# A change to a kernel

A Trainium2 kernel in Tile. Each change is traced through the code before it is run; then its result is given, and at the end why.

## The inputs

From the reference program:

~~~python
kernel_name = 'mk_sandwich_d1_jaxref_r2_b403cd'
_drawn_inputs = setup_inputs
def setup_inputs(seed: int=0):
    np.random.seed(seed)
    _w = jnp.asarray
    def _L0_attn_setup():
        import jax, jax.numpy as jnp
        import numpy as np
        H = 16
        W = 64
        NEG = -1000000000.0
        def _neighborhood(t, nb):
            tp = jnp.pad(t, ((0, 0), (W, W), (0, 0), (0, 0)))
            idx = jnp.arange(nb)[:, None] * W + jnp.arange(3 * W)[None, :]
            return tp[:, idx]
        key = jax.random.key(seed)
        k0, k1, k2 = jax.random.split(key, 3)
        B, N, C = (2, 2048, 512)
        x = jax.random.normal(k0, (B, N, C), dtype=jnp.float32)
        w_qkv = jax.random.normal(k1, (C, 3 * C), dtype=jnp.float32) * 0.02
        w_out = jax.random.normal(k2, (C, C), dtype=jnp.float32) * 0.02
        b_out = jnp.zeros((C,), dtype=jnp.float32)
        return {'x': x, 'w_qkv': w_qkv, 'w_out': w_out, 'b_out': b_out}
    _L0_attn_in = _L0_attn_setup()
    def _L0_ffn_setup():
        import jax, jax.numpy as jnp
        import numpy as np
        B, N, D = (4, 1024, 512)
        SPARSITY = 0.01
        key = jax.random.key(seed)
        k1, k2, k3 = jax.random.split(key, 3)
        x = jax.random.normal(k1, (B, N, D), dtype=jnp.float32)
        spatial = jax.random.normal(k2, (D, D), dtype=jnp.float32) * 0.02
        freq = jnp.fft.fft(spatial, axis=-1)
        k = int(D * SPARSITY)
        mag = jnp.abs(freq)
        kth = jax.lax.top_k(mag, k)[0][:, -1:]
        w_sparse = jnp.where(mag >= kth, freq, 0.0 + 0j)
        bias = jax.random.normal(k3, (D,), dtype=jnp.float32) * 0.01
        return {'x': x, 'w_freq_real': jnp.real(w_sparse).astype(jnp.float32), 'w_freq_imag': jnp.imag(w_sparse).astype(jnp.float32), 'bias': bias}
    _L0_ffn_in = _L0_ffn_setup()
    _d = {'L0_attn_x': _L0_attn_in['x'], 'L0_attn_w_qkv': _L0_attn_in['w_qkv'], 'L0_attn_w_out': _L0_attn_in['w_out'], 'L0_attn_b_out': _L0_attn_in['b_out'], 'L0_ffn_w_freq_real': _L0_ffn_in['w_freq_real'], 'L0_ffn_w_freq_imag': _L0_ffn_in['w_freq_imag'], 'L0_ffn_bias': _L0_ffn_in['bias']}
    _x0 = _d['L0_attn_x']
    _d['L0_attn_x'] = jax.random.normal(jax.random.fold_in(jax.random.key(seed), 1), (2, 8192, 512), dtype=_x0.dtype)
    del _x0
    return _d
def setup_inputs(seed=0):
    import zlib
    import numpy as np
    out = dict(_drawn_inputs(seed))
    spreads = {'L0_attn_b_out': (0.0, 0.1)}
    factors = {'L0_ffn_bias': 8.0}
    for name, (base, spread) in spreads.items():
        noise = np.random.default_rng([zlib.crc32(name.encode()), seed]).standard_normal(out[name].shape)
        drawn = base * np.exp(spread * noise) if base else spread * noise
        out[name] = jnp.asarray(drawn.astype(out[name].dtype))
    for name, factor in factors.items():
        out[name] = (out[name] * factor).astype(out[name].dtype)
    return out
~~~

## The kernel

This version passes the check below.

~~~python
import math
from collections import defaultdict
from contextlib import ExitStack
import numpy as np
import concourse.bass as bass
import concourse.tile as tile
from concourse import mybir
from concourse.masks import make_identity
from concourse._compat import with_exitstack
F32 = mybir.dt.float32
F32R = mybir.dt.float32r
AF = mybir.ActivationFunctionType
ALU = mybir.AluOpType
AX = mybir.AxisListType
P = 128
H = 16
W = 64
HALF = W // 2
EPS = 1e-5
MASKED = -1e30
LOWEST = -3e38
TB = 512
NB = TB // P
WIN = P + W
ROWS = 100
@with_exitstack
def kernel_body(
    ctx: ExitStack,
    tc: tile.TileContext,
    x: bass.AP,
    w_qkv: bass.AP,
    w_out: bass.AP,
    b_out: bass.AP,
    w_real: bass.AP,
    w_imag: bass.AP,
    f_bias: bass.AP,
    dft: bass.AP,
    masks: bass.AP,
    spread: bass.AP,
    fold: bass.AP,
    out: bass.AP,
):
    nc = tc.nc
    B, N, C = x.shape
    DH = C // H
    KC = C // P
    R = P // DH
    NCHUNK = N // TB
    NG = N // W
    SCALE = DH**-0.5
    K0 = NG
    KW = NG + TB + W
    const = ctx.enter_context(tc.tile_pool(name="const", bufs=1))
    dram = ctx.enter_context(tc.tile_pool(name="dram", bufs=1, space=bass.MemoryType.DRAM))
    ident = const.tile([P, P], F32, name="ident")
    make_identity(nc, ident)
    identr = const.tile([P, P], F32R, name="identr")
    nc.vector.tensor_copy(identr, ident)
    neghalf = const.tile([P, NB], F32, name="neghalf")
    nc.gpsimd.memset(neghalf, -0.5)
    qkd = [[dram.tile([4, P, N], F32, name=f"qkd_{b}_{c}") for c in range(KC)] for b in range(B)]
    kgd = [dram.tile([KC, 2, P, NG], F32, name=f"kgd_{b}") for b in range(B)]
    vd = [dram.tile([N, C], F32, name=f"vd_{b}") for b in range(B)]
    attd = [dram.tile([KC, P, N], F32, name=f"attd_{b}") for b in range(B)]
    wfd = dram.tile([C, C], F32, name="wfd")
    def passes(ps, pairs):
        terms = []
        for (wh, wl), (mh, ml) in pairs:
            terms += [(wh, mh), (wh, ml), (wl, mh)]
        for i, (w, m) in enumerate(terms):
            nc.tensor.matmul(ps, w, m, start=(i == 0), stop=(i == len(terms) - 1))
    def mean_rstd(pool, mv, n, name):
        r = pool.tile([P, NB], F32, tag="rstd", name=f"rstd_{name}", bufs=6)
        nc.gpsimd.tensor_scalar_add(r[:, :n], mv[:, :, 1], EPS)
        nc.gpsimd.tensor_tensor(r[:, :n], r[:, :n], neghalf[:, :n], ALU.pow)
        return r
    def stats(pool, mv, src, name):
        bs = pool.tile([P, 6], F32, tag="bs", name=f"bs_{name}", bufs=4)
        nc.vector.bn_stats(bs, src)
        nc.vector.bn_aggr(mv, bs)
    order = [(b, n) for b in range(B) for n in range(NCHUNK)]
    with ExitStack() as cx:
        wp = cx.enter_context(tc.tile_pool(name="wp", bufs=1))
        ld = cx.enter_context(tc.tile_pool(name="ld", bufs=2))
        ps_t = cx.enter_context(tc.tile_pool(name="ps_t", bufs=2, space=bass.MemoryType.PSUM))
        ps_m = cx.enter_context(tc.tile_pool(name="ps_m", bufs=6, space=bass.MemoryType.PSUM))
        wh = wp.tile([P, KC, 3 * C], F32R, name="wh")
        wl = wp.tile([P, KC, 3 * C], F32R, name="wl")
        xs = {}
        def load_x(k):
            if k < len(order):
                b, n = order[k]
                t = ld.tile([P, NB, C], F32, tag="x", name=f"x_{k}")
                nc.sync.dma_start(
                    out=t, in_=x[b, n * TB : (n + 1) * TB, :].rearrange("(j p) c -> p j c", p=P)
                )
                xs[k] = t
        with tc.tile_pool(name="setup", bufs=1) as sp:
            def split_of(src, shape, name, tag=None, bufs=1):
                hi = sp.tile(shape, F32R, tag=f"{tag or name}h", name=f"{name}_h", bufs=bufs)
                lo = sp.tile(shape, F32R, tag=f"{tag or name}l", name=f"{name}_l", bufs=bufs)
                nc.scalar.copy(hi, src)
                nc.vector.tensor_tensor(lo, src, hi, ALU.subtract)
                return hi, lo
            def loaded(src, name):
                hi = sp.tile([P, KC, C], F32R, name=f"{name}_h")
                lo = sp.tile([P, KC, C], F32R, name=f"{name}_l")
                for kc in range(KC):
                    t = sp.tile([P, C], F32, tag="raw", name=f"{name}_{kc}", bufs=4)
                    nc.sync.dma_start(out=t, in_=src[kc * P : (kc + 1) * P, :])
                    nc.scalar.copy(hi[:, kc], t)
                    nc.vector.tensor_tensor(lo[:, kc], t, hi[:, kc], ALU.subtract)
                return hi, lo
            wr = loaded(w_real, "wr")
            cs = loaded(dft[0], "cs")
            wi = loaded(w_imag, "wi")
            sn = loaded(dft[1], "sn")
            load_x(0)
            for kc in range(KC):
                for i in range(3):
                    cols = slice(i * C, (i + 1) * C)
                    t = sp.tile([P, C], F32, tag="raw", name=f"w_{kc}_{i}", bufs=4)
                    nc.sync.dma_start(out=t, in_=w_qkv[kc * P : (kc + 1) * P, cols])
                    nc.scalar.copy(wh[:, kc, cols], t)
                    nc.vector.tensor_tensor(wl[:, kc, cols], t, wh[:, kc, cols], ALU.subtract)
            load_x(1)
            def product(ps, terms):
                passes(
                    ps,
                    [
                        ((a[0][:, k, cols], a[1][:, k, cols]), (f[0][:, k], f[1][:, k]))
                        for a, f, cols in terms
                        for k in range(KC)
                    ],
                )
            aT = [sp.tile([P, KC, C], F32R, name=f"aT_{i}") for i in range(2)]
            bT = [sp.tile([P, KC, C], F32R, name=f"bT_{i}") for i in range(2)]
            for oc in range(KC):
                cols = slice(oc * P, (oc + 1) * P)
                pa = ps_m.tile([P, C], F32, tag="mm", name=f"pa_{oc}")
                product(pa, [(wr, cs, cols), (wi, sn, cols)])
                nc.scalar.copy(aT[0][:, oc], pa)
                nc.vector.tensor_tensor(aT[1][:, oc], pa, aT[0][:, oc], ALU.subtract)
                pb = ps_m.tile([P, C], F32, tag="mm", name=f"pb_{oc}")
                product(pb, [(wi, cs, cols)])
                pc = ps_m.tile([P, C], F32, tag="mm", name=f"pc_{oc}")
                product(pc, [(wr, sn, cols)])
                b1 = sp.tile([P, C], F32, tag="raw", name=f"b1_{oc}", bufs=4)
                nc.scalar.copy(b1, pb)
                b2 = sp.tile([P, C], F32, tag="raw", name=f"b2_{oc}", bufs=4)
                nc.vector.tensor_tensor(b2, pc, b1, ALU.subtract)
                nc.scalar.copy(bT[0][:, oc], b2)
                nc.vector.tensor_tensor(bT[1][:, oc], b2, bT[0][:, oc], ALU.subtract)
            for dc in range(KC):
                cols = slice(dc * P, (dc + 1) * P)
                pm = ps_m.tile([P, C], F32, tag="mm", name=f"pm_{dc}")
                product(pm, [(aT, cs, cols), (bT, sn, cols)])
                m = sp.tile([P, C], F32, tag="raw", name=f"m_{dc}", bufs=4)
                nc.scalar.mul(m, pm, 1.0 / C)
                nc.sync.dma_start(out=wfd[dc * P : (dc + 1) * P, :], in_=m)
        wk = cx.enter_context(tc.tile_pool(name="wk", bufs=2))
        xT = {}
        kgs = {}
        def prepare(k):
            st = {}
            def norm():
                mv = wk.tile([P, NB, 2], F32, tag="mv", name=f"mv_{k}")
                for j in range(NB):
                    stats(wk, mv[:, j, :], xs[k][:, j, :], f"x{k}_{j}")
                st["mv"], st["r"] = mv, mean_rstd(wk, mv, NB, f"x{k}")
                xT[k] = [wk.tile([P, KC, TB], F32R, tag=f"xT{i}", name=f"xT{i}_{k}") for i in range(2)]
            def trans(j):
                xn = wk.tile([P, C], F32, tag="xn", name=f"xn_{k}_{j}")
                nc.vector.tensor_scalar(
                    xn, xs[k][:, j, :], st["mv"][:, j, 0:1], st["r"][:, j : j + 1], ALU.subtract, ALU.mult
                )
                pt = ps_t.tile([P, KC, P], F32, tag="t", name=f"pt_{k}_{j}")
                for kc in range(KC):
                    nc.tensor.transpose(pt[:, kc, :], xn[:, kc * P : (kc + 1) * P], ident)
                hi, lo = (t[:, :, j * P : (j + 1) * P] for t in xT[k])
                nc.scalar.copy(hi, pt)
                nc.vector.tensor_tensor(lo, pt, hi, ALU.subtract)
                if j == NB - 1:
                    load_x(k + 2)
            return [norm] + [lambda j=j: trans(j) for j in range(NB)]
        def project(k, c, st, is_k):
            b, n = order[k]
            hi, lo = xT[k]
            pp = ps_m.tile([P, TB], F32, tag="mm", name=f"pp_{k}_{c}_{is_k}")
            cols = slice(is_k * C + c * P, is_k * C + (c + 1) * P)
            passes(pp, [((wh[:, kc, cols], wl[:, kc, cols]), (hi[:, kc], lo[:, kc])) for kc in range(KC)])
            nc.scalar.copy(st[:, 2 * is_k], pp)
            nc.vector.tensor_tensor(st[:, 2 * is_k + 1], pp, st[:, 2 * is_k], ALU.subtract)
            if is_k:
                G = TB // W
                nc.gpsimd.tensor_copy(kgs[b][:, c, :, n * G : (n + 1) * G], st[:, 2:4, ::W])
                nc.sync.dma_start(
                    out=qkd[b][c][:, :, n * TB : (n + 1) * TB].rearrange("i p t -> p i t"),
                    in_=st.bitcast(F32),
                )
        def values(k, j, vs):
            hi, lo = xT[k]
            toks = slice(j * P, (j + 1) * P)
            pv = ps_m.tile([P, C], F32, tag="mm", name=f"pv_{k}_{j}")
            passes(
                pv,
                [((hi[:, kc, toks], lo[:, kc, toks]), (wh[:, kc, 2 * C :], wl[:, kc, 2 * C :])) for kc in range(KC)],
            )
            if j % 2:
                nc.vector.tensor_copy(vs[:, j], pv)
            else:
                nc.scalar.copy(vs[:, j], pv)
        for st in prepare(0):
            st()
        for k, (b, n) in enumerate(order):
            if n == 0:
                kgs[b] = wk.tile([P, KC, 2, NG], F32R, tag="kgs", name=f"kgs_{b}")
            todo = prepare(k + 1) if k + 1 < len(order) else []
            for c in range(KC):
                st = wk.tile([P, 4, TB], F32R, tag="qk", name=f"qk_{k}_{c}", bufs=3)
                project(k, c, st, 0)
                if todo:
                    todo.pop(0)()
                project(k, c, st, 1)
            vs = wk.tile([P, NB, C], F32, tag="v", name=f"v_{k}")
            for j in range(NB):
                values(k, j, vs)
                if todo:
                    todo.pop(0)()
            nc.sync.dma_start(
                out=vd[b][n * TB : (n + 1) * TB, :].rearrange("(j p) c -> p j c", p=P), in_=vs
            )
            if n == NCHUNK - 1:
                nc.sync.dma_start(
                    out=kgd[b].rearrange("c i p g -> p c i g"), in_=kgs[b].bitcast(F32)
                )
    with ExitStack() as cx:
        kp = cx.enter_context(tc.tile_pool(name="kp", bufs=1))
        wk = cx.enter_context(tc.tile_pool(name="wk2", bufs=2))
        ps_s = cx.enter_context(tc.tile_pool(name="ps_s", bufs=2, space=bass.MemoryType.PSUM))
        ps_p = cx.enter_context(tc.tile_pool(name="ps_p", bufs=3, space=bass.MemoryType.PSUM))
        ps_n = cx.enter_context(tc.tile_pool(name="ps_n", bufs=2, space=bass.MemoryType.PSUM))
        ps_d = cx.enter_context(tc.tile_pool(name="ps_d", bufs=1, space=bass.MemoryType.PSUM))
        mask = kp.tile([P, 3, WIN], F32, name="mask")
        nc.sync.dma_start(out=mask, in_=masks.rearrange("v q k -> q v k"))
        bsel = kp.tile([2 * 8 * R, 8, P], F32R, name="bsel")
        ks = [kp.tile([ROWS, R, KW], F32R, name=f"ks_{c}") for c in range(KC)]
        t = wk.tile([2 * 8 * R, 8, P], F32, tag="ptg", name="spread_f", bufs=4)
        nc.sync.dma_start(out=t, in_=spread.rearrange("j k m -> k j m"))
        nc.vector.tensor_copy(bsel, t)
        t = wk.tile([ROWS, KW], F32, tag="ptl", name="fold_f", bufs=4)
        nc.sync.dma_start(out=t[96:ROWS, :], in_=fold)
        for c in range(KC):
            nc.vector.tensor_copy(
                ks[c][96:ROWS], t[96:ROWS, :].unsqueeze(1).to_broadcast([ROWS - 96, R, KW])
            )
        ones = kp.tile([P, 8, DH], F32, name="ones")
        nc.gpsimd.memset(ones, 0.0)
        for j in range(8):
            nc.gpsimd.memset(ones[:, j, j : j + 1], 1.0)
        units = [(b, n, c) for b in range(B) for n in range(NCHUNK) for c in range(KC)]
        QS, MX, PT, VT, NUM, DEN, VG, RR = {}, {}, {}, {}, {}, {}, {}, {}
        def heads(ap):
            return ap.rearrange("(r d) t -> d r t", d=DH)
        def load_unit(u):
            if not 0 <= u < len(units):
                return
            b, n, c = units[u]
            qs = wk.tile([ROWS, R, TB], F32R, tag="qs", name=f"qs_{u}", bufs=4)
            QS[u] = qs
            lo, hi = n * TB - HALF, (n + 1) * TB + HALF
            a, z = max(lo, 0), min(hi, N)
            if a > lo:
                nc.gpsimd.memset(ks[c][0:96, :, K0 : K0 + a - lo].bitcast(F32), 0.0)
            if z < hi:
                nc.gpsimd.memset(ks[c][0:96, :, K0 + z - lo : KW].bitcast(F32), 0.0)
            for g, (q, k) in enumerate([(0, 2), (0, 3), (1, 2)]):
                rows = slice(g * DH, (g + 1) * DH)
                nc.sync.dma_start(
                    out=qs[rows].bitcast(F32), in_=heads(qkd[b][c][q, :, n * TB : (n + 1) * TB])
                )
                nc.sync.dma_start(
                    out=ks[c][rows, :, K0 + a - lo : K0 + z - lo].bitcast(F32),
                    in_=heads(qkd[b][c][k, :, a:z]),
                )
                if n == 0:
                    nc.sync.dma_start(
                        out=ks[c][rows, :, 0:NG].bitcast(F32), in_=heads(kgd[b][c, k - 2])
                    )
        def load_values(b, n):
            vt = wk.tile([P, NB, C], F32, tag="vt", name=f"vt_{b}_{n}")
            vh = wk.tile([W, C], F32, tag="vh", name=f"vh_{b}_{n}")
            t0 = n * TB
            if n == 0:
                nc.gpsimd.memset(vh[0:HALF], 0.0)
                nc.sync.dma_start(out=vh[HALF:W], in_=vd[b][0:HALF, :])
            else:
                nc.sync.dma_start(out=vh, in_=vd[b][t0 - HALF : t0 + HALF, :])
            whole = NB if n < NCHUNK - 1 else NB - 1
            nc.sync.dma_start(
                out=vt[:, 0:whole],
                in_=vd[b][t0 + HALF : t0 + HALF + whole * P, :].rearrange("(m p) c -> p m c", p=P),
            )
            if whole < NB:
                nc.gpsimd.memset(vt[P - HALF :, whole], 0.0)
                nc.sync.dma_start(out=vt[0 : P - HALF, whole], in_=vd[b][t0 + HALF + whole * P :, :])
            if n == 0:
                VG[b] = wk.tile([NG, C], F32, tag="vg", name=f"vg_{b}")
                nc.sync.dma_start(out=VG[b], in_=vd[b].rearrange("(g w) c -> g w c", w=W)[:, 0, :])
            VT[b, n] = (vt, vh)
        def scores(u, i):
            b, n, c = units[u]
            j, r = divmod(i, R)
            if i == 0:
                MX[u] = wk.tile([P, NB, 2, R], F32, tag="mx", name=f"mx_{u}", bufs=3)
            mx = MX[u]
            qs = QS[u]
            ps = ps_s.tile([P, 2, WIN], F32, tag="s", name=f"s_{u}_{i}")
            k = ks[c][0:96, r, :]
            both = bass.AP(tensor=k.tensor, offset=k.offset, ap=[k.ap[0], [K0 + j * P, 2], [1, WIN]])
            nc.tensor.matmul(ps, qs[0:96, r, j * P : (j + 1) * P], both, start=True, stop=True)
            nc.vector.tensor_reduce(mx[:, j, 0, r : r + 1], ps[:, 0, 0:NG], AX.X, ALU.max)
            variant = 0 if n == 0 and j == 0 else 2 if n == NCHUNK - 1 and j == NB - 1 else 1
            junk = wk.tile([P, WIN], F32, tag="junk", name=f"junk_{u}_{i}")
            nc.vector.tensor_tensor_reduce(
                junk, ps[:, 1, :], mask[:, variant, :], 1.0, LOWEST, ALU.add, ALU.max, mx[:, j, 1, r : r + 1]
            )
        def negate(u):
            mx = MX.pop(u)
            mm = wk.tile([P, NB, 2, 2 * R], F32R, tag="mm", name=f"mm_{u}")
            flat = mx.rearrange("p j g r -> p j (g r)")
            nc.vector.tensor_scalar_mul(mm[:, :, 0], flat, -1.0)
            nc.vector.scalar_tensor_tensor(mm[:, :, 1], flat, -1.0, mm[:, :, 0], ALU.mult, ALU.subtract)
            MX[u] = mm
        def maxima(u):
            mm = MX.pop(u)
            pm = ps_s.tile([4 * R, NB, P], F32, tag="s", name=f"pm_{u}")
            for j in range(NB):
                nc.tensor.matmul(
                    pm[:, j], mm[:, j].rearrange("p i k -> p (i k)"), identr, start=True, stop=True
                )
            mr = wk.tile([4 * R, TB], F32R, tag="mr", name=f"mr_{u}")
            nc.scalar.copy(mr, pm.rearrange("k j q -> k (j q)"))
            md = dram.tile([4 * R, TB], F32, tag="md", name=f"md_{u}", bufs=3)
            nc.sync.dma_start(out=md, in_=mr.bitcast(F32))
            nc.sync.dma_start(
                out=QS[u][96:ROWS].bitcast(F32), in_=md.rearrange("(k r) t -> k r t", r=R)
            )
        def exp_pieces(u):
            b, n, c = units[u]
            qs = QS[u]
            pieces = []
            PT[u] = []
            def key_block(ps, r, lo, m, q0, w):
                nc.tensor.matmul(
                    ps, ks[c][0:ROWS, r, lo : lo + m], qs[0:ROWS, r, q0 : q0 + w], start=True, stop=True
                )
            for pair in range(R // 2):
                t = {}
                def start(t=t, pair=pair):
                    t["g"] = wk.tile([NG, 2, TB], F32, tag="ptg", name=f"ptg_{u}_{pair}", bufs=4)
                    t["l"] = wk.tile([P, 2, 4 * WIN], F32, tag="ptl", name=f"ptl_{u}_{pair}", bufs=4)
                    PT[u].append((t["g"], t["l"]))
                def glob(i, t=t, pair=pair):
                    if i == 0:
                        start(t, pair)
                    r = 2 * pair + i
                    ps = ps_p.tile([P, TB], F32, tag="p", name=f"pg_{u}_{r}")
                    key_block(ps[0:NG], r, 0, NG, 0, TB)
                    nc.scalar.activation(t["g"][:, i], ps[0:NG], AF.Exp, scale=SCALE)
                def first(i, t=t, pair=pair):
                    r = 2 * pair + i
                    ps = ps_p.tile([P, TB], F32, tag="p", name=f"pa_{u}_{r}")
                    key_block(ps[:, 0:WIN], r, K0 + W, P, 0, WIN)
                    key_block(ps[:, WIN : 2 * WIN], r, K0 + W + P, P, P, WIN)
                    key_block(ps[:, 2 * WIN :], r, K0 + W + 3 * P, P, 3 * P, P)
                    nc.scalar.activation(t["l"][:, i, 0 : 2 * WIN], ps[:, 0 : 2 * WIN], AF.Exp, scale=SCALE)
                    nc.scalar.activation(
                        t["l"][:, i, 3 * WIN : 3 * WIN + P], ps[:, 2 * WIN :], AF.Exp, scale=SCALE
                    )
                def second(t=t, pair=pair):
                    ps = ps_p.tile([P, TB], F32, tag="p", name=f"pb_{u}_{pair}")
                    for i in range(2):
                        r = 2 * pair + i
                        key_block(ps[:, i * WIN : (i + 1) * WIN], r, K0 + W + 2 * P, P, 2 * P, WIN)
                    for i in range(2):
                        r = 2 * pair + i
                        key_block(ps[0:W, 2 * WIN + i * W : 2 * WIN + (i + 1) * W], r, K0, W, 0, W)
                    pl = t["l"]
                    nc.scalar.activation(
                        pl[:, :, 2 * WIN : 3 * WIN],
                        ps[:, 0 : 2 * WIN].rearrange("p (i w) -> p i w", i=2),
                        AF.Exp,
                        scale=SCALE,
                    )
                    nc.scalar.activation(
                        pl[0:W, :, 3 * WIN + P :],
                        ps[0:W, 2 * WIN :].rearrange("p (i w) -> p i w", i=2),
                        AF.Exp,
                        scale=SCALE,
                    )
                    low = pl.rearrange("p i (m w) -> p (i m) w", w=WIN)[:, :, 0:P]
                    nc.gpsimd.affine_select(
                        low, low, [[0, 8], [1, P]], ALU.is_ge, 0.0, base=-1, channel_multiplier=-1
                    )
                    for i in range(2):
                        high = pl[:, i, 0 : 3 * WIN].rearrange("p (m w) -> p m w", w=WIN)[:, :, W:]
                        nc.gpsimd.affine_select(
                            high, high, [[0, 3], [-1, P]], ALU.is_ge, 0.0, base=0, channel_multiplier=1
                        )
                    tail = pl[:, :, 3 * WIN + W : 3 * WIN + P]
                    nc.gpsimd.affine_select(
                        tail, tail, [[0, 2], [-1, W]], ALU.is_ge, 0.0, base=0, channel_multiplier=1
                    )
                    half = pl[0:W, :, 3 * WIN + P :]
                    nc.gpsimd.affine_select(
                        half, half, [[0, 2], [-1, W]], ALU.is_ge, 0.0, base=0, channel_multiplier=1
                    )
                    if n == 0:
                        nc.gpsimd.memset(pl[0:HALF, :, 3 * WIN + P :], 0.0)
                    if n == NCHUNK - 1:
                        nc.gpsimd.memset(pl[P - HALF :, :, 3 * WIN : 3 * WIN + P], 0.0)
                pieces += [lambda f=glob: f(0), lambda f=first: f(0), lambda f=glob: f(1), lambda f=first: f(1), second]
            return pieces
        def value_pieces(u):
            b, n, c = units[u]
            vt, vh = VT[b, n]
            vg = VG[b]
            NUM[u] = wk.tile([P, 2, TB], F32, tag="num", name=f"num_{u}", bufs=8)
            if c == 0:
                DEN[b, n] = ps_d.tile([P, TB], F32, tag="d", name=f"den_{b}_{n}")
            den = DEN[b, n]
            acc = {}
            def each(fn):
                for r in range(R):
                    g, l = PT[u][r // 2]
                    fn(r, slice(r * DH, (r + 1) * DH), slice((c * R + r) * DH, (c * R + r + 1) * DH), g[:, r % 2], l[:, r % 2])
            def add(ps, rows, q0, w, lhsT, rhs, start):
                nc.tensor.matmul(
                    ps[rows, q0 : q0 + w],
                    lhsT,
                    rhs,
                    start=start,
                    stop=True,
                    skip_group_check=True,
                )
            def num_g():
                acc["g"] = ps_n.tile([P, TB], F32, tag="n", name=f"ng_{u}")
                each(lambda r, rows, cols, g, l: add(acc["g"], rows, 0, TB, vg[:, cols], g, True))
                nc.scalar.copy(NUM[u][:, 0], acc["g"])
            def den_g():
                each(lambda r, rows, cols, g, l: add(den, rows, 0, TB, ones[0:NG, 2 * c], g, c == 0))
            blocks = [(3 * WIN + P, W, 0, W)] + [
                (m * WIN, P, m * P, WIN if m < NB - 1 else P) for m in range(NB)
            ]
            def local(which, is_num):
                if is_num and 0 in which:
                    acc["l"] = ps_n.tile([P, TB], F32, tag="n", name=f"nl_{u}")
                ps = acc["l"] if is_num else den
                for i in which:
                    at, keys, q0, w = blocks[i]
                    v = vh if i == 0 else vt[:, i - 1]
                    each(
                        lambda r, rows, cols, g, l: add(
                            ps,
                            rows,
                            q0,
                            w,
                            v[:, cols] if is_num else ones[0:keys, 2 * c + 1],
                            l[0:keys, at : at + w],
                            is_num and i == 0,
                        )
                    )
                if is_num and len(blocks) - 1 in which:
                    nc.scalar.copy(NUM[u][:, 1], acc["l"])
            def last():
                local((3, 4), False)
                PT.pop(u)
                if c == KC - 1:
                    denominators(b, n)
            return [
                num_g,
                lambda: local((0, 1, 2), True),
                lambda: local((3, 4), True),
                den_g,
                lambda: local((0, 1, 2), False),
                last,
            ]
        def denominators(b, n):
            ds = wk.tile([P, TB], F32, tag="ds", name=f"ds_{b}_{n}")
            nc.scalar.copy(ds, DEN.pop((b, n)))
            dd = dram.tile([R * 8, TB], F32, tag="dd", name=f"dd_{b}_{n}", bufs=2)
            for r in range(R):
                nc.sync.dma_start(out=dd[r * 8 : (r + 1) * 8, :], in_=ds[r * DH : r * DH + 8, :])
            dc = wk.tile([P, R * 8 * TB // P], F32, tag="dc", name=f"dc_{b}_{n}")
            nc.sync.dma_start(out=dc, in_=dd.rearrange("k (a t) -> (k a) t", t=dc.shape[1]))
            RR[b, n] = dc
        def reciprocals(b, n):
            dc = RR.pop((b, n))
            rc = wk.tile(list(dc.shape), F32, tag="rc", name=f"rc_{b}_{n}")
            nc.vector.reciprocal(rc, dc)
            rs = wk.tile([P, 2, dc.shape[1]], F32R, tag="rs", name=f"rs_{b}_{n}")
            nc.vector.tensor_copy(rs[:, 0], rc)
            nc.vector.tensor_tensor(rs[:, 1], rc, rs[:, 0], ALU.subtract)
            rd = dram.tile([2, R * 8, TB], F32, tag="rd", name=f"rd_{b}_{n}", bufs=2)
            nc.sync.dma_start(
                out=rd.rearrange("i k (a t) -> (k a) i t", t=dc.shape[1]), in_=rs.bitcast(F32)
            )
            rr = wk.tile([2 * R * 8, TB], F32R, tag="rr", name=f"rr_{b}_{n}")
            nc.sync.dma_start(out=rr.bitcast(F32), in_=rd.rearrange("i k t -> (i k) t"))
            RR[b, n] = rr
        def combine(u):
            b, n, c = units[u]
            num = NUM.pop(u)
            for g in range(2):
                ps = ps_p.tile([P, TB], F32, tag="p", name=f"pr_{u}_{g}")
                nc.tensor.matmul(ps, bsel[:, 2 * c + g], RR[b, n], start=True, stop=True)
                nc.vector.tensor_tensor(num[:, g], ps, num[:, g], ALU.mult)
            att = wk.tile([P, TB], F32, tag="att", name=f"att_{u}")
            nc.gpsimd.tensor_tensor(att, num[:, 0], num[:, 1], ALU.add)
            nc.sync.dma_start(out=attd[b][c, :, n * TB : (n + 1) * TB], in_=att)
        later = defaultdict(list)
        NU = len(units)
        STEPS = R * NB
        PUT = [0, 1, 3, 4, 6, 8, 9, 11, 12, 14]
        PUT_V = [2, 4, 6, 9, 11, 14]
        load_unit(0)
        for s in range(-2, NU + 5):
            ex = exp_pieces(s) if 0 <= s < NU else []
            va = value_pieces(s - 1) if 0 <= s - 1 < NU else []
            for i in range(STEPS):
                for fn in later.pop((s, i), []):
                    fn()
                if i == 1 and 0 <= s + 1 < NU:
                    maxima(s + 1)
                if i == 4:
                    load_unit(s + 3)
                if i == 8 and 0 <= s + 1 < NU and units[s + 1][2] == 0:
                    load_values(*units[s + 1][:2])
                if 0 <= s + 2 < NU:
                    scores(s + 2, i)
                    if i == STEPS - 1:
                        negate(s + 2)
                if ex and i in PUT:
                    ex[PUT.index(i)]()
                if va and i in PUT_V:
                    va[PUT_V.index(i)]()
            if va and units[s - 1][2] == KC - 1:
                b, n, _ = units[s - 1]
                later[s + 1, 7].append(lambda b=b, n=n: reciprocals(b, n))
                for c in range(KC):
                    later[s + 2 + c // 2, 5 + 8 * (c % 2)].append(
                        lambda u=s - 1 - (KC - 1) + c: combine(u)
                    )
    with ExitStack() as cx:
        kp = cx.enter_context(tc.tile_pool(name="kp3", bufs=1))
        ld = cx.enter_context(tc.tile_pool(name="ld3", bufs=2))
        wk = cx.enter_context(tc.tile_pool(name="wk3", bufs=2))
        ps_o = cx.enter_context(tc.tile_pool(name="ps_o", bufs=3, space=bass.MemoryType.PSUM))
        ps_t = cx.enter_context(tc.tile_pool(name="ps_t3", bufs=2, space=bass.MemoryType.PSUM))
        ps_f = cx.enter_context(tc.tile_pool(name="ps_f", bufs=3, space=bass.MemoryType.PSUM))
        at, xs = {}, {}
        def load_chunk(k):
            if k >= len(order):
                return
            b, n = order[k]
            toks = slice(n * TB, (n + 1) * TB)
            t = ld.tile([P, KC, TB], F32, tag="att", name=f"att_{k}")
            nc.sync.dma_start(out=t, in_=attd[b][:, :, toks].rearrange("c p t -> p c t"))
            at[k] = t
            xs[k] = ld.tile([P, NB, C], F32, tag="x", name=f"x3_{k}", bufs=3)
            nc.sync.dma_start(out=xs[k], in_=x[b, toks, :].rearrange("(j p) c -> p j c", p=P))
        load_chunk(0)
        bo = kp.tile([P, C], F32, name="bo")
        bf = kp.tile([P, C], F32, name="bf")
        nc.sync.dma_start(out=bo, in_=b_out.partition_broadcast(P))
        nc.sync.dma_start(out=bf, in_=f_bias.partition_broadcast(P))
        def weights(src, name):
            hi = kp.tile([P, KC, C], F32R, name=f"{name}_h")
            lo = kp.tile([P, KC, C], F32R, name=f"{name}_l")
            t = kp.tile([P, KC, C], F32, name=f"{name}_f")
            nc.sync.dma_start(out=t, in_=src.rearrange("(k p) c -> p k c", p=P))
            nc.scalar.copy(hi, t)
            nc.vector.tensor_tensor(lo, t, hi, ALU.subtract)
            return hi, lo
        wo = weights(w_out, "wo")
        wf = weights(wfd, "wf")
        load_chunk(1)
        def split_att(k):
            hi = wk.tile([P, KC, TB], F32R, tag="ah", name=f"ah_{k}")
            lo = wk.tile([P, KC, TB], F32R, tag="al", name=f"al_{k}")
            t = at.pop(k)
            for c in range(KC):
                nc.scalar.copy(hi[:, c], t[:, c])
                nc.gpsimd.tensor_tensor(lo[:, c], t[:, c], hi[:, c], ALU.subtract)
            at[k] = (hi, lo)
        def add_normalized(ps, bias, res, name):
            t = wk.tile([P, C], F32, tag="t", name=f"t_{name}", bufs=3)
            nc.vector.tensor_tensor(t, ps, bias, ALU.add)
            mv = wk.tile([P, 1, 2], F32, tag="mv", name=f"mv_{name}", bufs=6)
            stats(wk, mv[:, 0, :], t, name)
            r = mean_rstd(wk, mv, 1, name)
            sh = wk.tile([P, 1], F32, tag="sh", name=f"sh_{name}", bufs=6)
            nc.gpsimd.tensor_tensor(sh, mv[:, 0, 0:1], r[:, 0:1], ALU.mult)
            nc.gpsimd.tensor_scalar_mul(sh, sh, -1.0)
            nc.scalar.activation(t, t, AF.Identity, bias=sh, scale=r[:, 0:1])
            nc.gpsimd.tensor_tensor(res, res, t, ALU.add)
        def steps_of(k, j):
            b, n = order[k]
            name = f"{k}_{j}"
            st = {}
            def project():
                if j == 0:
                    split_att(k)
                    load_chunk(k + 2)
                hi, lo = at[k]
                toks = slice(j * P, (j + 1) * P)
                ps = ps_o.tile([P, C], F32, tag="o", name=f"po_{name}")
                passes(ps, [((hi[:, c, toks], lo[:, c, toks]), (wo[0][:, c], wo[1][:, c])) for c in range(KC)])
                xt = xs[k][:, j, :]
                add_normalized(ps, bo, xt, f"a{name}")
                mv = wk.tile([P, 1, 2], F32, tag="mv", name=f"mvf_{name}", bufs=6)
                stats(wk, mv[:, 0, :], xt, f"f{name}")
                r = mean_rstd(wk, mv, 1, f"f{name}")
                st["xn"] = wk.tile([P, C], F32, tag="xn", name=f"xn3_{name}", bufs=4)
                nc.vector.tensor_scalar(st["xn"], xt, mv[:, 0, 0:1], r[:, 0:1], ALU.subtract, ALU.mult)
            def trans():
                pt = ps_t.tile([P, KC, P], F32, tag="t", name=f"pt3_{name}")
                for kc in range(KC):
                    nc.tensor.transpose(pt[:, kc, :], st["xn"][:, kc * P : (kc + 1) * P], ident)
                hi = wk.tile([P, KC, P], F32R, tag="xh", name=f"xh_{name}")
                lo = wk.tile([P, KC, P], F32R, tag="xl", name=f"xl_{name}")
                nc.scalar.copy(hi, pt)
                nc.vector.tensor_tensor(lo, pt, hi, ALU.subtract)
                st["xT"] = (hi, lo)
            def ffn():
                hi, lo = st["xT"]
                ps = ps_f.tile([P, C], F32, tag="f", name=f"pf_{name}")
                passes(ps, [((hi[:, c], lo[:, c]), (wf[0][:, c], wf[1][:, c])) for c in range(KC)])
                add_normalized(ps, bf, xs[k][:, j, :], f"o{name}")
                if j == NB - 1:
                    nc.sync.dma_start(
                        out=out[b, n * TB : (n + 1) * TB, :].rearrange("(j p) c -> p j c", p=P), in_=xs.pop(k)
                    )
            return project, trans, ffn
        blocks = [steps_of(k, j) for k in range(len(order)) for j in range(NB)]
        for i in range(len(blocks) + 2):
            if i >= 2:
                blocks[i - 2][1]()
            if i < len(blocks):
                blocks[i][0]()
            if i >= 2:
                blocks[i - 2][2]()
_INS = [
    "L0_attn_x",
    "L0_attn_w_qkv",
    "L0_attn_w_out",
    "L0_attn_b_out",
    "L0_ffn_w_freq_real",
    "L0_ffn_w_freq_imag",
    "L0_ffn_bias",
]
def _dft(n):
    turn = np.outer(np.arange(n), np.arange(n)) % n * (2.0 * math.pi / n)
    return np.stack([np.cos(turn), np.sin(turn)]).astype(np.float32)
def _masks():
    q = np.arange(P)[:, None]
    k = np.arange(WIN)[None, :]
    inside = (k >= q) & (k < q + W)
    seen = np.stack([inside & (k >= HALF), inside, inside & (k < P + HALF)])
    return np.where(seen, 0.0, MASKED).astype(np.float32)
def _spread(r, dh):
    s = np.zeros((8, 2, r, 8, r, dh), np.float32)
    for j in range(8):
        for h in range(r):
            s[j, :, h, j, h, :] = 1.0
    return s.reshape(8, 2 * r * 8, r * dh)
def _fold(ng):
    f = np.zeros((4, ng + TB + W), np.float32)
    f[0::2, :ng] = 1.0
    f[1::2, ng:] = 1.0
    return f
def kernel(**inputs):
    import concourse.bacc as bacc
    from concourse.bass_utils import run_bass_kernel_spmd
    nc = bacc.Bacc("TRN2", target_bir_lowering=False, num_devices=1)
    given = {name: np.ascontiguousarray(inputs[name]) for name in _INS}
    _, N, C = given["L0_attn_x"].shape
    given |= {"dft": _dft(C), "masks": _masks(), "spread": _spread(P // (C // H), C // H), "fold": _fold(N // W)}
    arrays, args = {}, []
    for name, a in given.items():
        arrays[f"in_{name}_dram"] = a
        args.append(
            nc.dram_tensor(f"in_{name}_dram", a.shape, mybir.dt.from_np(a.dtype), kind="ExternalInput").ap()
        )
    shape = given["L0_attn_x"].shape
    args.append(nc.dram_tensor("out_0_dram", shape, F32, kind="ExternalOutput").ap())
    with tile.TileContext(nc) as tc:
        kernel_body(tc, *args)
    r = run_bass_kernel_spmd(nc, [arrays], core_ids=[0])
    return r.results[0]["out_0_dram"]
~~~

## The check

Each version is built for the chip and then run in the instruction-level simulator with its race detector on. The run must end, and the outputs must be finite and agree with the reference within bounds. A version can fail by a data race, a semaphore race, a deadlock, NaN or inf, wrong values, a read of memory that it has not written, or a refusal by the build. The simulator fills memory that was never written with NaN and refuses most reads of bytes that still belong to an earlier tile. Tile gives a tile its slot at its first write; tiles of one tag take their slots in the order in which the code first writes them, while other ready work may be reordered; a deadlock over slots is found when the kernel is built.

## Change 1, to the kernel above

~~~diff
--- before.py
+++ after.py
@@ -79,6 +79,7 @@
         nc.vector.bn_stats(bs, src)
         nc.vector.bn_aggr(mv, bs)
     order = [(b, n) for b in range(B) for n in range(NCHUNK)]
+    ctx.enter_context(tc.manual_schedule())
     with ExitStack() as cx:
         wp = cx.enter_context(tc.tile_pool(name="wp", bufs=1))
         ld = cx.enter_context(tc.tile_pool(name="ld", bufs=2))
~~~

### Trace

1. The only hunk adds `ctx.enter_context(tc.manual_schedule())` after `order` is built. It alters no shape, tag, bank, index or operand. It covers all three phases, because `ctx` closes only when `kernel_body` returns. What it touches is scheduling: every rotating pool tag and every engine queue. The name is taken to mean that instructions keep the order in which the code writes them, with waits still generated.

2. Constants: C=512, DH=32, R=4, KC=4, NB=4, N=8192, NCHUNK=16, NG=128, so `order` has 32 chunks. With a fixed order the question per tag is: does a tile's first write come after the last read of the tile whose slot it takes?

3. Phase one, tag `x`, 2 slots. `load_x(k + 2)` stands in `trans(NB-1)` after the `tensor_scalar` that reads `xs[k]`. x_2 takes x_0's slot after its last read. `raw` (4), `mm` (6 banks), `t` (2) and `xn` (2) are each consumed within their steps. `xT` has 2 slots: chunk k+1 is written during iteration k, and chunk k+2 only in iteration k+1, when chunk k is finished. `qk` (3) and `v` (2) are stored in the iteration that writes them. This phase closes.

4. Phase two, `qs`, 4 slots. `load_unit(s + 3)` at i=4: unit 4 loads at s=1, and unit 0's last exp piece was at s=0, i=14. `ptg`/`ptl`, 4 slots, two pairs per unit: at s=2, i=0 unit 2 needs a slot. Units 0 and 1 hold four, but unit 0's last value piece ran at s=1, i=14. Exactly enough.

5. `d`, 1 slot: `den_g` of unit 4 first writes at s=5, i=9, while `denominators` for units 0 to 3 read it at s=4, i=14. `num`, 8 slots: unit 8 is first written at s=9, i=2, and unit 0 was combined at s=6, i=5. `vt`/`vh`, 2 slots: the loads come at s=-1, 3 and 7, and the first group's last use is at s=4. `rr`, `mx` and `mm` rotate with room. No tag here needs reordering.

6. Phase three, tag `att`, 2 slots: `split_att(k)` precedes `load_chunk(k + 2)` and reads all of `at[k]`, so that slot's readers come earlier. `ah`/`al`: chunk k is split after the project of block 4k-1. `xh`, `xn`, `t` and `o` also close.

7. Tag `x` in phase three: `xs[k] = ld.tile(..., tag="x", ..., bufs=3)`. Does the load of chunk k+2 follow the store of chunk k-1? The last loop runs, per i, `blocks[i - 2][1]()`, `blocks[i][0]()`, `blocks[i - 2][2]()`. Block 4k is projected at i=4k, and there `load_chunk(k + 2)` is written. The store `in_=xs.pop(k)` for chunk k-1 belongs to ffn of block 4k-1, which runs at i=4k+1.

8. By hand. Before the loop, x3_0 and x3_1 fill two slots. i=0: `load_chunk(2)` fills the third. i=4, k=1: `load_chunk(3)` needs x3_0's slot. At that point ffn has run for blocks 0 and 1 only. Block 2's ffn comes later in i=4; block 3's ffn and the store of x3_0 come at i=5. So the first write of x3_3 stands before the last accesses of x3_0. A middle trip, k=16, has the same shape: x3_18 at i=64 against the store of x3_15 at i=65. The last load, x3_31 at i=116, needs x3_28, stored at i=117.

9. Could waits on separate engines dissolve this? The load is `nc.sync.dma_start(out=xs[k], ...)` and the store is `nc.sync.dma_start(out=out[...], in_=xs.pop(k))`: the same issuing queue. The Trainium skill's DMA page says that a semaphore wait happens on the issuing sequencer before dispatch. The load for x3_3 therefore blocks SP until x3_0 is released, while the store that releases it stands behind on SP. That is a cycle under any fixed program order.

10. Why the passing version closes this: ready work may be reordered around a load that waits for a slot, so blocks 2 and 3 and the store go first. The new line takes that freedom away.

11. Weighing: operands, bounds and values are unchanged, so only ordering is at stake. The forecast is a slot deadlock over tag `x` of `ld3` at x3_3, certain once order is fixed, and met when the kernel is built. The remaining doubt is the unseen meaning of `manual_schedule`.

Verdict before the run: it deadlocks (chance of passing: 8 in 100).

### Result

The version deadlocked.

~~~text
DeadlockException: Deadlock detected!
Tile x3_3_38677 (needed by I-38678, InstDMACopy from kernel.py::573) is waiting for a slot of tag 'x' of pool 'ld3' (bufs=3); all of that tag's slots are held by x3_0_38404, x3_1_38424, x3_2_38438.
If the tiles on a line above must be live at the same time, raise bufs= for their tag or give some of them another tag.
  line 699, in kernel: with tile.TileContext(nc) as tc:
~~~

## Trying a fix

Steps 7 to 9 found this fault: x3_3 is the load that `load_chunk(k + 2)` writes at i=4, and the holders x3_0, x3_1 and x3_2 fill the three slots of tag 'x' in 'ld3'. A fourth slot keeps the early load.

~~~diff
--- before.py
+++ after.py
@@ -570,5 +570,5 @@
             nc.sync.dma_start(out=t, in_=attd[b][:, :, toks].rearrange("c p t -> p c t"))
             at[k] = t
-            xs[k] = ld.tile([P, NB, C], F32, tag="x", name=f"x3_{k}", bufs=3)
+            xs[k] = ld.tile([P, NB, C], F32, tag="x", name=f"x3_{k}", bufs=4)
             nc.sync.dma_start(out=xs[k], in_=x[b, toks, :].rearrange("(j p) c -> p j c", p=P))
         load_chunk(0)
~~~

With four slots, chunk k+2, loaded at i=4k, takes the slot of chunk k-2, stored at i=4k-3, so the release precedes the load in written order. The slot adds 8 KiB per partition; the phase's large tiles then total about 154 KiB, below the usable 208 KiB. The other tags of phase three are read out before reuse. What remains is some fault of the fixed order that this deadlock hid. Chance of passing: 88 in 100.

The patched version passed the check.

The run confirms that a fourth slot ends the deadlock with `tc.manual_schedule()` kept and the early load where it stood; the patched version was not run on a chip. The patch cures the fault: chunk k+2 now reuses the slot of chunk k-2, whose store is already written. It adds no order and gives up 8 KiB per partition. The run does not measure the 154 KiB total; it shows only that the tiles fit.

## Why change 1 failed

The deciding rule follows from the code once the order is fixed: where the same queue issues both, the first write of a slot's next tile must stand after the last access of the tile that held the slot. The early load stands in the passing kernel too. There, ready work could be reordered ahead of the waiting load. `tc.manual_schedule()` evidently withdraws that freedom, though its body is not printed.

On a chip. The build stops while the instructions are being ordered, so no program exists and nothing reaches a chip.

The trace in hindsight. The forecast was right. Steps 7 and 8 decided it, and their pairs of i hold when recounted.

Step 1 rested on a guess about `manual_schedule`, whose body is not printed, and step 11 kept that doubt. The result bears out that the written order binds at this slot. The shared-queue cycle of step 9 is likely but not shown, since the message speaks only of slots, and "under any fixed program order" is too wide: an order with the store written before the load has no such cycle. The patched version keeps the new line and leaves phases one and two untouched, so its pass supports the conclusions of steps 3 to 5 that those tags close.

To carry over. When a change fixes the schedule to the written order, check for each rotating tag that the write which reuses a slot stands after the old tile's last access. Prefetches written a step before the store that frees their slot fail this.
